# A change to a kernel

A Trainium2 kernel in raw Bass. Each change is traced through the code before it is run; then its result is given, and at the end why.

## The inputs

The reference program's inputs, by name, type and shape:

~~~text
x: float32 [4, 512, 512]
ctx_512: float32 [4, 512, 128]
L0_xattn_W0: float32 [8, 128, 64]
L0_xattn_a_self0: float32 [8, 64]
L0_xattn_a_neigh0: float32 [8, 64]
L0_xattn_b0: float32 [8, 64]
L0_xattn_W1: float32 [8, 512, 64]
L0_xattn_a_self1: float32 [8, 64]
L0_xattn_a_neigh1: float32 [8, 64]
L0_xattn_b1: float32 [8, 64]
L0_ffn_gate_w: float32 [8, 512]
L0_ffn_gate_proj: float32 [8, 352, 512]
L0_ffn_up_proj: float32 [8, 352, 512]
L0_ffn_down_proj: float32 [8, 512, 352]
L1_xattn_W_k: float32 [128, 128]
L1_xattn_b_k: float32 [128]
L1_xattn_ln_gamma: float32 [512]
L1_xattn_ln_beta: float32 [512]
L1_ffn_w_gate: float32 [512, 2048]
L1_ffn_w_up: float32 [512, 2048]
L1_ffn_w_down: float32 [2048, 512]
~~~

## The kernel

This version passes the check below. Parts that the changes do not touch are left out, as marked.

~~~python
from contextlib import ExitStack
import concourse.bass as bass
from concourse import mybir
F32 = mybir.dt.float32
F32R = mybir.dt.float32r
BF16 = mybir.dt.bfloat16
I32 = mybir.dt.int32
ALU = mybir.AluOpType
ACT = mybir.ActivationFunctionType
AX = mybir.AxisListType
P = 128
B, N, D = 4, 512, 512
T = B * N // P
TB = N // P
DC = D // P
CTX = 128
H, FO = 8, 64
E, FE = 8, 352
RE = -(-FE // P)
I = 2048
Q, RQ = I // (4 * P), 4
UNITS = Q * B
ORDER = [(b, (q - b) % Q) for b in range(B) for q in range(Q)]
# ... lines 24 to 31 stand in the diff
SLOPE = 0.2
MASK = 1e10
GAP_MIN = 65536.0
BOUND_MAX = 16000.0
LN2 = 0.6931472
EXP_SCALE = 1e-30
REAL = 2 * B * N // P + E - 1
NEXT, MORE = 16, 32
FILLED = 29
BIG = 65536.0
def load_expert(sp, rt, dram, e, gate_up=True, down=True):
    at = slice(e, e + 1) if isinstance(e, int) else bass.ds(e, 1)
    for d in range(DC if gate_up else 0):
        sp.dma_start(rt["raw_gu"][:, d], dram["moe_gu"][at, :, d].rearrange("o p k f -> (o p) k f")
                     ).then_inc(rt["ld_gu"], 16)
    for r in range(RE if down else 0):
        sp.dma_start(rt["raw_dn"][:, r], dram["moe_dn"][at, :, r].rearrange("o p n -> (o p) n")
                     ).then_inc(rt["ld_dn"], 16)
class Chain:
    def __init__(self, eng, sem):
        self.eng, self.sem, self.n = eng, sem, 0
    def link(self, ins):
        self.n += 1
        ins.then_inc(self.sem, 1)
        self.eng.wait_ge(self.sem, self.n)
def product3(eng, out, lhs_hi, lhs_lo, rhs_hi, rhs_lo, start, stop):
    eng.matmul(out, lhs_hi, rhs_lo, start=start, stop=False)
    eng.matmul(out, lhs_lo, rhs_hi, start=False, stop=False)
    return eng.matmul(out, lhs_hi, rhs_hi, start=False, stop=stop)
class Norm:
    def __init__(self, tag, sb, sem, X, ident, negh, banks, buffers=2, order=None, xn=None):
        self.order = order or [t % len(banks) for t in range(T)]
        self.X, self.ident, self.negh, self.banks, self.nb = X, ident, negh, banks, buffers
        self.stats = sb(tag + "stats", [P, TB, 6], F32)
        self.mv = sb(tag + "mean_var", [P, T, 2], F32)
        self.ve = sb(tag + "var_eps", [P, T], F32)
        self.rstd = sb(tag + "rstd", [P, T], F32)
        self.nmean = sb(tag + "minus_mean", [P, T], F32)
        self.xn = sb(tag + "xn", [P, buffers, D], F32) if xn is None else xn
        self.var_ready = sem(tag + "var_ready")
        self.rstd_ready = sem(tag + "rstd_ready")
        self.xn_ready = sem(tag + "xn_ready")
        self.turned = sem(tag + "turned")
        self.hi_done = sem(tag + "hi_done")
        self.lo_done = sem(tag + "lo_done")
    def bank(self, t):
        return self.banks[self.order[t]]
    def dve_stats(self, chain, c):
        for i in range(TB):
            ins = chain.eng.bn_stats(self.stats[:, i, :], self.X[:, TB * c + i, :])
        chain.link(ins)
        for i in range(TB):
            ins = chain.eng.bn_aggr(self.mv[:, TB * c + i, :], self.stats[:, i, :])
        chain.link(ins)
        chain.eng.tensor_scalar(self.ve[:, TB * c:TB * c + TB], self.mv[:, TB * c:TB * c + TB, 1], EPS, None,
                                ALU.add).then_inc(self.var_ready, 1)
    def pool_rstd(self, eng, c):
        eng.wait_ge(self.var_ready, c + 1)
        s = slice(TB * c, TB * c + TB)
        eng.tensor_tensor(self.rstd[:, s], self.ve[:, s], self.negh[:, 0:TB], ALU.pow).then_inc(self.rstd_ready, 1)
    def dve_stats_for_act(self, chain, c):
        for i in range(TB):
            ins = chain.eng.bn_stats(self.stats[:, i, :], self.X[:, TB * c + i, :])
        chain.link(ins)
        for i in range(TB):
            ins = chain.eng.bn_aggr(self.mv[:, TB * c + i, :], self.stats[:, i, :])
        chain.link(ins)
        s = slice(TB * c, TB * c + TB)
        chain.eng.tensor_scalar(self.nmean[:, s], self.mv[:, s, 0], -1.0, None, ALU.mult)
        chain.eng.tensor_scalar(self.ve[:, s], self.mv[:, s, 1], EPS, None, ALU.add).then_inc(self.var_ready, 1)
    def pool_rstd_for_act(self, eng, c):
        eng.wait_ge(self.var_ready, c + 1)
        s = slice(TB * c, TB * c + TB)
        eng.tensor_tensor(self.rstd[:, s], self.ve[:, s], self.negh[:, 0:TB], ALU.pow).then_inc(self.rstd_ready, 1)
        eng.wait_ge(self.rstd_ready, 2 * c + 1)
        eng.tensor_tensor(self.nmean[:, s], self.nmean[:, s], self.rstd[:, s], ALU.mult).then_inc(self.rstd_ready, 1)
    def act_norm(self, eng, t):
        if t % TB == 0:
            eng.wait_ge(self.rstd_ready, 2 * (t // TB) + 2)
        if t >= self.nb:
# ... lines 112 to 124 left out
        before = [n for n in range(t) if self.order[n] == self.order[t]]
# ... lines 126 to 232 left out
class Rank:
    J, HALF, CONST = 2 * T, T, 9
    def __init__(self, sb, sem, outer, lo, count_bank, idx_bank, tab_bank, got, index_ready, off_space, blk_space):
# ... lines 236 to 255 left out
        self.earlier = sb("earlier", [P, E, E])
# ... lines 257 to 270 left out
        self.last = sb("last", [P, 1])
# ... lines 272 to 283 left out
        self.counted, self.blk_made, self.tok_made, self.hot = (
            sem_(n) for n in ("counted", "blk_made", "tok_made", "hot"))
# ... lines 286 to 338 left out
    def pe_count(self, pe, c):
# ... lines 340 to 349 left out
        for i in range(TB):
            earlier = self.ksum[:, c, :] if i == 0 else self.keep[:, t0 + i - 1, :]
            ins = pe.matmul(columns(i), self.ones[:, :], earlier.unsqueeze(1).broadcast_to([P, TB - i, E]), start=False,
# ... lines 353 to 377 left out
    def dve_places(self, chain):
# ... lines 379 to 386 left out
        link(dve.tensor_tensor(self.earlier[:, :, :], self.blocks[:, :].unsqueeze(1).broadcast_to([P, E, E]),
                               self.before_e[:, :, :], ALU.mult))
        link(dve.tensor_reduce(self.start[:, :], self.earlier[:, :, :], AX.X, ALU.add))
# ... lines 390 to 447 left out
def gather_rows(pool, rt, ident, g, b, got, index_ready):
    at = slice(g, g + 1) if isinstance(g, int) else bass.ds(g, 1)
    pool.tensor_copy(rt["index"][b][:, :], rt["token"][:, at]).then_inc(index_ready, 1)
    pool.wait_ge(index_ready, g + 1)
    pool.tensor_tensor(rt["spacer"][:, :], ident[:, 0:1], ident[:, 0:1], ALU.mult)
    pool.indirect_dma_start(out=rt["rows"][:, b, :], out_offset=None, in_=rt["xn_dram"],
                            in_offset=bass.IndirectOffsetOnAxis(ap=rt["index"][b][:, 0:1], axis=0)).then_inc(got, 16)
# ... lines 455 to 1166 left out
                                lc.link(dve.reciprocal(den[:, :], den[:, :]))
                                dve.wait_ge(q["mixed"], n + 1)
                                lc.link(dve.tensor_scalar(z[:, bass.ds(h * FO, FO)], ps[:, 4, 0:FO], den[:, 0:1], None,
                                                          ALU.mult))
                                lc.link(dve.tensor_copy(tmp[:, 0:1], den[:, 0:1]))
                                lc.end()
                            lc = LoopChain(dve, q["chain_z"], 3 if layer == 0 else 4, t)
                            lc.link(dve.tensor_tensor(z[:, :], z[:, :], bias[:, layer, :], ALU.add))
                            dve.tensor_scalar(ez[:, :], z[:, :], 0.0, None, ALU.min).then_inc(q["z_ready"], 1)
                            dve.wait_ge(q["ez_ready"], t + 1)
                            lc.link(dve.tensor_scalar(ez[:, :], ez[:, :], -1.0, None, ALU.add))
                            if layer == 0:
                                dve.scalar_tensor_tensor(out=z[:, :], in0=z[:, :], scalar=0.0, in1=ez[:, :],
                                                         op0=ALU.max, op1=ALU.add).then_inc(q["y_ready"], 1)
                                dve.wait_ge(q["y_turned"], t + 1)
                                lc.link(dve.tensor_copy(hT[:, :, bass.ds(t * P, P)],
                                                        ps[:, 5, :].rearrange("p (m n) -> p m n", m=DC)))
                            else:
                                lc.link(dve.scalar_tensor_tensor(out=z[:, :], in0=z[:, :], scalar=0.0, in1=ez[:, :],
                                                                 op0=ALU.max, op1=ALU.add))
                                lc.link(dve.tensor_tensor(X[:, bass.ds(t, 1), :], X[:, bass.ds(t, 1), :], z[:, :], ALU.add))
                            lc.end()
        nc.clear_and_free_semaphores(sems)
        nc.all_engine_barrier()
class Units:
    def __init__(self, tag, outer, w, x_hi, x_lo):
        ps = outer["ps"]
        self.w, self.w_hi, self.w_lo, self.x_hi, self.x_lo = [], [], [], x_hi, x_lo
        for t in w:
            self.add_weights(t)
        self.GU = [ps[:, k, :] for k in range(3)]
        self.ACC = [ps[:, 3 + k, :] for k in range(3)]
        sem = outer["sem"]
        self.store = outer["w_store"].rearrange("t p s (k n) -> t p s k n", k=3)
        self.got_gu, self.got_dn, self.got_last = (
            [sem(f"{tag}{name}{r}") for r in range(RQ)] for name in ("got_gu", "got_dn", "got_last"))
        self.gates, self.products = sem(tag + "gates"), sem(tag + "products")
        self.silu, self.hid_made = sem(tag + "silu"), sem(tag + "hid_made")
        self.hid_hi_done, self.hid_lo_done = sem(tag + "hid_hi_done"), sem(tag + "hid_lo_done")
        self.acc_done, self.acc_free = sem(tag + "acc_done"), sem(tag + "acc_free")
        self.raw = outer["dram"]["ffn"]
        self.stage = [outer["raw"][:, 4 * D:6 * D]] + [outer["fresh_raw"][:, k, :] for k in range(2)]
        self.raw_got = [sem(f"{tag}raw_got{k}") for k in range(3)]
        self.raw_hi, self.raw_lo = sem(tag + "raw_hi"), sem(tag + "raw_lo")
        self.kept_gu, self.kept_dn = ([sem(f"{tag}kept_{name}{r}") for r in range(RQ)] for name in ("gu", "dn"))
        self.place = {}
        for n in range(UNITS):
            for slot in range(1, RQ + 1):
                for piece in self.pieces(n, slot):
                    self.place[piece] = len(self.place)
    @staticmethod
    def pieces(n, slot):
        down = (("down", n - 1, slot - 1),) if n - 1 in FRESH and slot <= RQ // 2 else ()
        gate_up = (("gate_up", n + 1, slot - 1),) if n + 1 in FRESH else ()
        return down + gate_up
    def piece_stage(self, piece):
        return self.stage[self.place[piece] % 3].rearrange("p (k n) -> p k n", k=2)
    def piece_tiles(self, piece):
        kind, s, i = piece
        return ((i, 0), (i, 1)) if kind == "gate_up" else ((2 * i, 2), (2 * i + 1, 2))
    def load_piece(self, sp, piece):
        kind, s, i = piece
        at, t = self.place[piece], RQ * QUARTER[s]
        if at >= 3:
            sp.wait_ge(self.raw_lo, at - 2)
        if kind == "gate_up":
            sp.dma_start(self.stage[at % 3], self.raw[t + i][:, 0:2 * D]).then_inc(self.raw_got[at % 3], 16)
        else:
            sp.dma_start(self.piece_stage(piece), self.raw[t + 2 * i:t + 2 * i + 2, :, 2 * D:3 * D].rearrange("r p n -> p r n")
                         ).then_inc(self.raw_got[at % 3], 16)
    def keep_piece(self, sp, piece):
        kind, s, i = piece
        t = RQ * QUARTER[s]
        sp.wait_ge(self.raw_lo, self.place[piece] + 1)
        if kind == "gate_up":
            sp.dma_start(self.store[t + i, :, :, 0:2, :], self.w[i][:, :, 0:2, :].bitcast(F32)).then_inc(self.kept_gu[i], 16)
        else:
            for r in (2 * i, 2 * i + 1):
                sp.dma_start(self.store[t + r, :, :, 2, :], self.w[r][:, :, 2, :].bitcast(F32)).then_inc(self.kept_dn[r], 16)
    def act_piece(self, act, piece):
# ... lines 1247 to 1258 stand in the diff
        kind, s, i = piece
        stage = self.piece_stage(piece)
        dve.wait_ge(self.raw_hi, self.place[piece] + 1)
        if kind == "gate_up":
            dve.tensor_tensor(self.w_lo[i][:, 0:2, :], stage, self.w_hi[i][:, 0:2, :].bitcast(F32), ALU.subtract
                               ).then_inc(self.raw_lo, 1)
        else:
            for k, r in enumerate((2 * i, 2 * i + 1)):
                ins = dve.tensor_tensor(self.w_lo[r][:, 2, :], stage[:, k, :], self.w_hi[r][:, 2, :].bitcast(F32),
                                         ALU.subtract)
            ins.then_inc(self.raw_lo, 1)
    @staticmethod
    def loads(s):
        return s + 1 - sum(f <= s for f in FRESH)
    def wait_gate_up(self, pe, n, r):
        s = SPLIT[n]
        if s in FRESH:
            pe.wait_ge(self.raw_lo, self.place["gate_up", s, r] + 1)
        else:
            pe.wait_ge(self.got_gu[r], 16 * self.loads(s))
    def wait_down(self, pe, n, r):
        s = SPLIT[n]
        if s in FRESH:
            pe.wait_ge(self.raw_lo, self.place["down", s, r // 2] + 1)
        elif self.down_at(n) == 2:
            pe.wait_ge(self.got_dn[r], 16 * self.loads(s))
        else:
            pe.wait_ge(self.got_last[r], 16)
    def gate_bank(self, n, r):
        return self.GU[2 * (RQ * n + r) % 3]
    def up_bank(self, n, r):
        return self.GU[(2 * (RQ * n + r) + 1) % 3]
    @staticmethod
    def down_at(n):
        return 0 if n == UNITS - 1 and FIRST[SPLIT[n]] == n else 2
    def acc(self, n, i):
        return self.ACC[(TB * n + i) % 3]
    def add_weights(self, t):
        self.w.append(t)
        self.w_hi.append(t[:, 0])
        self.w_lo.append(t[:, 1])
    def fetch_gate_up(self, pool, s, r):
# ... lines 1301 to 1307 stand in the diff
        got = self.got_dn if k == 2 else self.got_last
# ... lines 1309 to 1315 stand in the diff
    def pe_gate_up(self, pe, n, r, up_only=False):
        c = ORDER[n][0] % 2
        x_hi, x_lo = self.x_hi[c], self.x_lo[c]
        self.wait_gate_up(pe, n, r)
        for j, bank in ((0, self.gate_bank(n, r)), (1, self.up_bank(n, r)))[1 if up_only else 0:]:
            m = 2 * (RQ * n + r) + j - 3
            if m >= 0:
                pe.wait_ge((self.silu, self.hid_made)[m % 2], m // 2 + 1)
            for d in range(DC):
                w = slice(P * d, P * d + P)
                ins = product3(pe, bank, self.w_hi[r][:, j, w], self.w_lo[r][:, j, w], x_hi[:, d, :], x_lo[:, d, :],
                               d == 0, d == DC - 1)
            ins.then_inc((self.gates, self.products)[j], 1)
    def pe_down(self, pe, n, tiles):
        k = self.down_at(n)
        for r in range(RQ):
            self.wait_down(pe, n, r)
        for i in tiles:
            if TB * n + i >= 3:
                pe.wait_ge(self.acc_free, TB * n + i - 2)
            at = slice(P * i, P * i + P)
            for r in range(RQ):
                ins = product3(pe, self.acc(n, i), self.hid_hi[:, r, at], self.hid_lo[:, r, at], self.w_hi[r][:, k, :],
                               self.w_lo[r][:, k, :], r == 0, r == RQ - 1)
            ins.then_inc(self.acc_done, 1)
    def act_silu(self, act, n, r, sg):
        k = RQ * n + r
        act.wait_ge(self.gates, k + 1)
        if k >= 2:
            act.wait_ge(self.hid_made, k - 1)
        act.activation(sg[:, k % 2, :], self.gate_bank(n, r), ACT.Silu).then_inc(self.silu, 1)
    def dve_hid(self, dve, n, r, sg, out):
        k = RQ * n + r
        dve.wait_ge(self.silu, k + 1)
        dve.wait_ge(self.products, k + 1)
        dve.tensor_tensor(out, sg[:, k % 2, :], self.up_bank(n, r), ALU.mult).then_inc(self.hid_made, 1)
def moe(nc, outer, dram):
    X, ident, ps, sem, rt = (outer[k] for k in ("X", "ident", "ps", "sem", "route"))
    FP = RE * P
    kd = outer["kv"]
    with ExitStack() as ctx:
        def sb(name, shape, dt=F32):
            return ctx.enter_context(nc.sbuf_tensor("m_" + name, shape, dt))
        rows, got = rt["rows"], rt["got"]
        y = sb("y", [P, 2, D])
        xT_hi = sb("xT_hi", [P, 2, DC, P], F32R)
        xT_lo = sb("xT_lo", [P, 2, DC, P], F32R)
        sg = sb("sg", [P, 2, FE])
        hid = sb("hid", [P, 2, FP])
        hT_hi = sb("hT_hi", [P, 2, RE, P], F32R)
        hT_lo = sb("hT_lo", [P, 2, RE, P], F32R)
        GATE = [ps[:, 0, 0:FE], ps[:, 1, 0:FE]]
        UP = [ps[:, 2, 0:FE], ps[:, 3, 0:FE]]
        XB, HB = ps[:, 4, :], ps[:, 5, 0:FP]
        ACC = [ps[:, 6, :], ps[:, 7, :]]
        x_turned, x_hi_done, x_lo_done = sem("m_x_turned"), sem("m_x_hi_done"), sem("m_x_lo_done")
        gate_done, up_done, silu = sem("m_gate_done"), sem("m_up_done"), sem("m_silu")
        hid_made = sem("m_hid_made")
        h_turned, h_hi_done, h_lo_done = sem("m_h_turned"), sem("m_h_hi_done"), sem("m_h_lo_done")
        down_done = sem("m_down_done")
        early = outer["early"]
        y_done = early["y_done"] = sem("m_y_done")
        stored = early["stored"] = [sem(f"m_stored{k}") for k in range(2)]
        gu_lo, dn_lo = sem("m_gu_lo"), sem("m_dn_lo")
        keys, first_key = outer["keys"], outer["first_key"]
        pre, pre_raw = outer["pre"], outer["pre_raw"]
        kd_lo, kvT_done, kvT_made, kvT_hi_done, kvT_lo_done, kv_turned, kv_hi_done = (
            sem("kv_" + n) for n in ("lo", "T_done", "T_made", "T_hi_done", "T_lo_done", "turned", "hi_done"))
        kv_lo_done = early["kv_lo_done"]
        gamma_ld, key_sum, centred, key_scaled = (sem("kv_" + n) for n in ("gamma_ld", "sum", "centred", "scaled"))
        mean = sb("kv_mean", [P, 2])
        pre_ld, pre_kept = ([sem(f"m_pre_{name}{k}") for k in range(n)] for name, n in (("ld", 4), ("kept", 2)))
        pre_hi, pre_lo = sem("m_pre_hi"), sem("m_pre_lo")
        gu_hi, dn_hi, ld_gu, ld_dn = rt["gu_hi"], rt["dn_hi"], rt["ld_gu"], rt["ld_dn"]
        def table(eng, g):
            at = slice(g, g + 1) if isinstance(g, int) else bass.ds(g, 1)
            return eng.value_load(rt["table"][0:1, at], min_val=0, max_val=2 * MORE - 1)
        def number(entry):
            return (entry & (NEXT - 1)).with_bounds(min_val=1, max_val=E)
        def other(entry):
            return bass.ds(entry & 1, 1)
        def pipeline(eng, body):
            for g in range(1, REAL):
                body(g, (g - 1) % 4, (g - 1) // 4)
        def chunk(m):
# ... lines 1401 to 1407 stand in the diff
        def key(b, part):
            return first_key[:, part, :] if b == 0 else keys[("hi", "lo")[part]][:, b - 1, :]
        CUT, MAKE, TURN = {29: 0, 30: 1, 31: 2, 32: 3}, {30: 0, 34: 1, 36: 2, 38: 3}, {31: 0, 35: 1, 37: 2}
        def at_key(g, table):
            return (table[g],) if g in table else ()
        GAMMA, SCALE_KEY, SPLIT_KEY = 33, 35, 36
        KEY_ORDER = {1: 1, 0: 2, 2: 3, 3: 4}
        def is_last(g):
            return g == REAL - 1
        def moe_sync(sp):
            def reload(e1):
                sp.wait_ge(gu_lo, e1 + 1)
                load_expert(sp, rt, dram, e1 + 1, down=False)
                sp.wait_ge(dn_lo, e1 + 1)
                load_expert(sp, rt, dram, e1 + 1, gate_up=False)
            def body(g, j, i):
                k = j % 2
                sp.wait_ge(y_done, g + 2)
                sp.dma_start(rt["y_dram"][(g - 1) * P:g * P, :], y[:, k, :]).then_inc(stored[k], 16)
                entry = table(sp, g)
                with sp.If((entry & MORE) != 0):
                    reload((entry & (NEXT - 1)).with_bounds(min_val=1, max_val=E - 2))
                if g in LOADS:
                    load_chunk(LOADS[g])
                if g == GAMMA:
                    sp.wait_ge(pre_lo, CHUNKS)
                    sp.dma_start(outer["gamma_early"], dram["gamma"].broadcast_to([P, N])).then_inc(gamma_ld, 16)
            def load_chunk(m):
                if m >= 4:
                    sp.wait_ge(pre_lo, m - 3)
                sp.dma_start(pre_raw[:, m % 4, :], chunk(m)).then_inc(pre_ld[m % 4], 16)
            sp.wait_ge(gu_lo, 1)
            load_expert(sp, rt, dram, 1, down=False)
            sp.wait_ge(dn_lo, 1)
            load_expert(sp, rt, dram, 1, gate_up=False)
            sp.dma_start(kd["wk_raw"], dram["wkT"]).then_inc(kd["loaded"], 16)
            sp.dma_start(kd["bk"][:, :], dram["bk"]).then_inc(kd["loaded"], 16)
# ... lines 1445 to 1451 stand in the diff
            sp.wait_ge(y_done, REAL + 2)
            sp.dma_start(rt["y_dram"][(REAL - 1) * P:REAL * P, :], y[:, 0, :]).then_inc(stored[0], 16)
        def moe_gpsimd(pool):
            def split_down(e1, at):
                pool.wait_ge(dn_hi, e1 + 1)
                pool.tensor_tensor(rt["dn_w_lo"][:, at], rt["raw_dn"], rt["dn_w_hi"][:, at].bitcast(F32),
                                   ALU.subtract).then_inc(dn_lo, 1)
            def split_chunk(m):
                k = m % 2
                pool.wait_ge(pre_hi, m + 1)
                pool.tensor_tensor(pre[:, k, 1, :], pre_raw[:, m % 4, :], pre[:, k, 0, :].bitcast(F32), ALU.subtract
                                   ).then_inc(pre_lo, 1)
                pool.wait_ge(pre_lo, m + 1)
                pool.dma_start(chunk_pair(m), pre[:, k, :, :].bitcast(F32)).then_inc(pre_kept[k], 16)
            def body(g, j, i):
                if g + 3 < REAL:
                    pool.wait_ge(x_turned, g)
                    gather_rows(pool, rt, ident, g + 3, j % 4, got[j % 4], rt["index_ready"])
                entry = table(pool, g)
                with pool.If((entry & NEXT) != 0):
                    split_down(number(entry), other(entry))
                if g in SPLITS:
                    split_chunk(SPLITS[g])
            for g in range(1, 4):
                gather_rows(pool, rt, ident, g, g, got[g], rt["index_ready"])
            split_down(1, slice(1, 2))
            pipeline(pool, body)
            pool.wait_ge(gu_lo, E)
            pool.wait_ge(dn_lo, E)
            last = pool.value_load(rt["last_block"][0:1, 0:1], min_val=FILLED - 1, max_val=REAL - 1)
            for k, count in ((0, 16 * (last >> 1) + 32), (1, 16 * ((last + 1) >> 1) + 16)):
                pool.wait_ge(stored[k], count)
                pool.tensor_tensor(rt["hold"][:, k:k + 1], ident[:, 0:1], ident[:, 0:1], ALU.mult)
            for k in range(2):
                for t in range(TB):
                    j = 2 * t + k
                    pool.indirect_dma_start(out=early["pair"][j], out_offset=None, in_=rt["y_dram"],
                                            in_offset=bass.IndirectOffsetOnAxis(ap=rt["slot"][:, j:j + 1], axis=0)
                                            ).then_inc(early["fetched"][j], 16)
            for n, (t, k) in enumerate(((0, 0), (1, 0), (0, 1), (1, 1), (2, 0), (3, 0))):
                row = early["pair"][2 * t + k]
                pool.wait_ge(early["fetched"][2 * t + k], 16)
                pool.tensor_tensor(row, row, rt["weight"][:, t, k:k + 1].broadcast_to([P, N]), ALU.mult
                                   ).then_inc(early["scaled"], 1)
                pool.wait_ge(early["scaled"], n + 1)
                if k == 1:
                    pool.wait_ge(early["added"], t + 1)
                pool.tensor_tensor(X[:, t, :], X[:, t, :], row, ALU.add).then_inc(early["added"], 1)
        def moe_tensor(pe):
            def turn_rows(b, loads):
                pe.wait_ge(got[b], 16 * loads)
                for d in range(DC):
                    ins = pe.transpose(XB[:, P * d:P * d + P], rows[:, b, P * d:P * d + P], ident[:, :])
                ins.then_inc(x_turned, 1)
            def product(bank, k, w, which):
                for d in range(DC):
                    ins = product3(pe, bank[k], xT_hi[:, k, d, :], xT_lo[:, k, d, :],
                                   rt["gu_w_hi"][:, w, d, which, :], rt["gu_w_lo"][:, w, d, which, :],
                                   d == 0, d == DC - 1)
                return ins
            def key_product(b):
                pe.wait_ge(kd_lo, b + 2)
                s = slice(N * b, N * b + N)
                product3(pe, XB, kd["wk_hi"][:, :], kd["wk_lo"][:, :], kd["c_hi"][:, s], kd["c_lo"][:, s], True, True
                         ).then_inc(kvT_done, 1)
            def key_turn(b):
                if b == 0:
                    pe.wait_ge(centred, 1)
                else:
                    pe.wait_ge(kvT_made, b + 1)
                for i in range(TB):
                    ins = pe.transpose(XB[:, P * i:P * i + P], kvT(b)[:, P * i:P * i + P], ident[:, :])
                ins.then_inc(kv_turned, 1)
            def turn_hidden(g, k):
                pe.wait_ge(hid_made, g + 3)
                for r in range(RE):
                    ins = pe.transpose(HB[:, P * r:P * r + P], hid[:, k, P * r:P * r + P], ident[:, :])
                ins.then_inc(h_turned, 1)
            def down(g, k, entry):
                w = bass.ds((entry + 1) & 1, 1)
# ... lines 1532 to 1573 left out
        def moe_scalar(act):
# ... lines 1575 to 1591 left out
            def body(g, j, i):
# ... lines 1593 to 1610 left out
                if g in SPLITS:
                    chunk_hi(SPLITS[g])
# ... lines 1613 to 1618 left out
            def kvT_hi(b):
                if b >= 1:
                    for k in range(2):
                        act.wait_ge(pre_kept[k], 16 * (CHUNKS // 2))
# ... lines 1623 to 2202 left out
def ffn(nc, outer, dram, out):
    X, ps, sem, rt = (outer[k] for k in ("X", "ps", "sem", "route"))
    HN = N // 2
    with ExitStack() as ctx:
# ... lines 2207 to 2232 left out
        def ffn_sync(sp):
# ... lines 2234 to 2243 left out
            for n in range(UNITS):
                if n % Q == 1 and n > Q:
                    c = n // Q - 1
                    sp.wait_ge(u.acc_free, TB * Q * (c + 1))
# ... lines 2248 to 2253 left out
        def ffn_gpsimd(pool):
# ... lines 2255 to 2270 left out
            for n in range(1, UNITS):
                for s in new(n - 1):
                    if s >= 1 and s not in FRESH:
# ... lines 2274 to 2276 left out
                for r in range(RQ):
                    for s in new(n + 1):
                        if s not in FRESH:
# ... lines 2280 to 2285 left out
        def ffn_tensor(pe):
# ... lines 2287 to 2299 left out
            for n in range(1, UNITS):
                for r in range(RQ):
                    slot_work(6 * n + r)
                    if r == 0 and n % Q == 0:
                        pe.wait_ge(later.lo_done[1], TB * (n // Q))
# ... lines 2305 to 2475 left out
def build(nc, dram, out):
    with ExitStack() as ctx:
# ... lines 2478 to 2496 left out
        outer["w_store"] = nc.dram_tensor("w_scratch", (Q * RQ, P, 2, 3 * D), F32, kind="Internal").ap()
        route_ = outer["route"] = {
# ... lines 2499 to 2508 left out
            "index": [sb(f"moe_index{k}", [P, 1], I32) for k in range(4)],
# ... lines 2510 to 2523 left out
        with ExitStack() as kv_inputs, ExitStack() as experts:
# ... lines 2525 to 2529 left out
            with ExitStack() as split_only:
                outer["pre"] = split_only.enter_context(nc.sbuf_tensor("pre", [P, 2, 2, CW], F32R))
                outer["pre_raw"] = split_only.enter_context(nc.sbuf_tensor("pre_raw", [P, 4, CW], F32))
# ... lines 2533 to 2575 left out
def kernel(x, ctx_512, L0_xattn_W0, L0_xattn_a_self0, L0_xattn_a_neigh0, L0_xattn_b0, L0_xattn_W1,
# ... lines 2577 to 2587 left out
    def quartet_in(w):
        return w.reshape(DC, P, Q, P, RQ).transpose(2, 4, 1, 0, 3).reshape(Q * RQ, P, D)
    a = {k: np.asarray(v) for k, v in locals().items() if hasattr(v, "shape")}
    arrays = {
# ... lines 2592 to 2606 left out
        "ffn": np.concatenate([quartet_in(a["L1_ffn_w_gate"]), quartet_in(a["L1_ffn_w_up"]),
                               a["L1_ffn_w_down"].reshape(Q, P, RQ, D).transpose(0, 2, 1, 3).reshape(Q * RQ, P, D)],
# ... lines 2609 to 2619 left out
~~~

## The check

Each version is built for the chip and then run in the instruction-level simulator with its race detector on. The run must end, and the outputs must be finite and agree with the reference within bounds. A version can fail by a data race, a semaphore race, a deadlock, NaN or inf, wrong values, a read of memory that it has not written, or a refusal by the build. The simulator fills memory that was never written with NaN and refuses most reads of bytes that still belong to an earlier tile.

## Change 1, to the kernel above

~~~diff
--- before.py
+++ after.py
@@ -24,8 +24,8 @@
 SPLIT = [sum(ORDER[k][1] != ORDER[k - 1][1] for k in range(1, n + 1)) for n in range(UNITS)]
 FIRST = [SPLIT.index(s) for s in range(SPLIT[-1] + 1)]
 QUARTER = [ORDER[n][1] for n in FIRST]
-CHUNKS, CW = 2 * RQ * (Q - 1), 3 * D // 2
-FRESH = (Q - 1,)
+CHUNKS, CW = 2 * RQ * (Q - 2), 3 * D // 2
+FRESH = (Q - 2, Q - 1)
 EPS = 1e-5
 EPS_ATT = 1e-6
 SCALE = float(D) ** -0.5
@@ -1247,12 +1247,17 @@
         kind, s, i = piece
         at, stage = self.place[piece], self.piece_stage(piece)
         act.wait_ge(self.raw_got[at % 3], 16 * (at // 3) + 16)
+        earlier = FRESH.index(s)
         if kind == "gate_up":
             act.wait_ge(self.products, RQ * (FIRST[s] - 1) + i + 1)
+            if earlier:
+                act.wait_ge(self.kept_gu[i], 16 * earlier)
             act.copy(self.w_hi[i][:, 0:2, :], stage).then_inc(self.raw_hi, 1)
         else:
             act.wait_ge(self.acc_done, TB * FIRST[s])
             for k, r in enumerate((2 * i, 2 * i + 1)):
+                if earlier:
+                    act.wait_ge(self.kept_dn[r], 16 * earlier)
                 ins = act.copy(self.w_hi[r][:, 2, :], stage[:, k, :])
             ins.then_inc(self.raw_hi, 1)
     def dve_piece(self, dve, piece):
@@ -1301,7 +1306,7 @@
         if s >= 1:
             pool.wait_ge(self.products, RQ * (FIRST[s] - 1) + r + 1)
             if s > FRESH[0]:
-                pool.wait_ge(self.kept_gu[r], 16)
+                pool.wait_ge(self.kept_gu[r], 16 * len(FRESH))
         pool.dma_start(self.w[r][:, :, 0:2, :], self.store[RQ * QUARTER[s] + r, :, :, 0:2, :]).then_inc(self.got_gu[r], 16)
     def fetch_down(self, pool, s, r):
         k = self.down_at(FIRST[s])
@@ -1309,7 +1314,7 @@
         if k == 2 and s >= 1:
             pool.wait_ge(self.acc_done, TB * FIRST[s])
             if s > FRESH[0]:
-                pool.wait_ge(self.kept_dn[r], 16)
+                pool.wait_ge(self.kept_dn[r], 16 * len(FRESH))
         elif k == 0:
             pool.wait_ge(self.products, RQ * FIRST[s] + r + 1)
         pool.dma_start(self.w[r][:, :, k, :], self.store[RQ * QUARTER[s] + r, :, :, 2, :]).then_inc(got[r], 16)
@@ -1401,7 +1406,7 @@
             return dram["ffn"][m // 2][:, CW * (m % 2):CW * (m % 2) + CW]
         def chunk_pair(m):
             return outer["w_store"][m // 2][:, :, CW * (m % 2):CW * (m % 2) + CW]
-        SPLITS = {1 + 4 * m // 3: m for m in range(CHUNKS)}
+        SPLITS = {1 + 2 * m: m for m in range(CHUNKS)}
         LOADS = {g - 3: m for g, m in SPLITS.items() if g > 3}
         def kvT(b):
             return kd["c_raw"][:, N * b:N * b + N]
@@ -1445,7 +1450,7 @@
             sp.dma_start(kd["c_raw"][:, :], dram["ctxT"]).then_inc(kd["loaded"], 16)
             for k in range(2):
                 sp.sem_inc(stored[k], 16)
-            for m in range(3):
+            for m in range(2):
                 load_chunk(m)
             reload(1)
             pipeline(sp, body)
~~~

### Trace

1. The diff, hunk by hunk.
 - `FRESH` goes from (3,) to (2, 3) and `CHUNKS` from 24 to 16; `CW` is unchanged.
 - `act_piece` gains `earlier` and waits on `kept_gu[i]` and `kept_dn[r]`.
 - `fetch_gate_up` and `fetch_down` wait for 32 in place of 16.
 - `SPLITS` becomes `{1 + 2 * m: m}`, and `LOADS` follows.
 - The preload in `moe_sync` goes from 3 chunks to 2.

2. Tables. `ORDER` gives quarters 0,1,2,3 | 3,0,1,2 | 2,3,0,1 | 1,2,3,0. So `FIRST` = 0,1,2,3,5,6,7,9,10,11,13,14,15 and `QUARTER` = 0,1,2,3,0,1,2,3,0,1,2,3,0. Splits 2 and 3 are quarters 2 and 3, at units 2 and 3, so `pieces` may compare unit numbers with `FRESH`. Unit 4 shares split 3.

3. Does `w_store` still have every row before it is fetched? The moe chunks cover `m // 2` = 0..7, which are quarters 0 and 1. Rows 8..15 come from `keep_piece`, with `t = RQ * QUARTER[s]` = 8 and 12. Pool fetches only splits outside `FRESH`: 0 and 1 from the moe chunks, then 4 onward. Quarter 2 is first fetched at s = 6 and quarter 3 at s = 7, both after the waits of step 8. All rows have a writer.

4. Moe schedule. Splits fall at g = 1, 3, 5, ..., 31, inside 1..38. `LOADS` takes g > 3: m = 2 at g = 2, m = 3 at g = 4, ..., m = 15 at g = 28. The two omitted are m = 0 and 1, exactly `range(2)`. So each chunk is loaded once and in order. The slot guard `sp.wait_ge(pre_lo, m - 3)` for m = 4 at g = 6 needs chunk 0, split at g = 1; m = 15 at g = 28 needs chunk 11, split at g = 23. No cycle arises there: the split needed lies five blocks before the load.

5. Do the finishing counts agree? `pre_kept[k]` gets 8 DMAs for each parity, total 128; `kvT_hi` waits `16 * (CHUNKS // 2)` = 128. `GAMMA` at g = 33 waits `pre_lo` 16, and the last split stands at g = 31. These counts agree. The body of `chunk_hi` is left out, but its chunk numbers are still consecutive from 0.

6. Piece places. n = 1 yields gate_up of split 2 at places 0..3. n = 2 yields gate_up of split 3 at 4..7. n = 3 yields down of split 2 at 8, 9, and n = 4 down of split 3 at 10, 11. No unit has both kinds. Stage `at % 3` is reused after `raw_lo >= at - 2`: place 3 waits for place 0's subtraction, which itself waited on `raw_hi`, so both readers of the stage are done. Place 11 expects `raw_got[2]` = 64, its fourth load. The counts are right.

7. Do Act's writes at the new unit run over bytes still in use? For ("gate_up", 2, i), Act waits `products >= 4*(2-1)+i+1` = 5+i, so unit 1 has finished tile i, and PE had waited for its fetch, `got_gu` = 16 * loads(1) = 32. No keep is pending, so `earlier` is 0. For ("gate_up", 3, i), Act waits `products >= 9+i` and `kept_gu[i] >= 16`. The keep DMA reads both hi and lo of `w[i]`; Act's wait covers hi, and DVE's lo write follows through `raw_hi`. Down for split 2 waits `acc_done >= 8`, units 0 and 1; down for split 3 waits 12 plus `kept_dn[r] >= 16` for each of the two rows. The Trainium skill's page on DMA warns that only the full 16 means all data has landed when one DMA is counted; 16 is what is awaited.

8. Can two keeps in flight share a semaphore and meet a wait falsely? The second keep on `kept_gu[i]` waits `raw_lo >= place + 1` (for i = 0, 5), which needs Act's write, which needs the first full 16. So the two increments are serial: at the wait for 16 only one DMA has been issued. The same chain holds for `kept_dn[r]`: places 8, 9 precede 10, 11. Pool's wait for 32 is thus both DMAs complete. It applies for `s > FRESH[0]` = 2, and Pool's next fetch is s = 4, where both keeps exist. It protects the bytes overwritten and the store rows read later.

9. Fetch counts. `loads(4)` = 5 - 2 = 3: fetches 0, 1 and 4. `loads(6)` = 5: 0, 1, 4, 5, 6. Unit 4 takes the `FRESH` branch through `SPLIT[4]` = 3. The last split, 12, has `down_at` 0 and uses `got_last`. For s = 1, `fetch_down` waits `acc_done >= 4` with no keep, and none has been issued on its bytes. Fine.

10. Can the new Act waits hang? Act at place 4 needs keep 0, which needs `raw_lo >= 1`; place 10 needs keeps 8 and 9's rows. That closes if Sync issues keep p before it waits for a load that needs a piece behind the new wait. Loading place 7 needs `raw_lo` 5, which needs place 4 and so keep 0. An interleaving of keep k with load k + 3 has no cycle: at keep 0, Sync needs only `raw_lo` 1. Issuing every load before any keep would hang, since load 7 would precede keep 0. The order is in lines 2234 to 2243, left out, so it cannot be settled; no printed line shows the bad order.

11. Does moving pieces one unit earlier block PE? Act's piece at n = 1, slot i + 1, waits for product 4 + i. PE's `up` matmul of k waits m = 2k - 2, hence `silu >= k`, which is silu k - 1. That does not depend on Act passing the piece, provided the slot follows silu k; the call site is left out. For down 2 at n = 3, Act needs unit 1's accumulations, due during n = 2; the relation is the one split 3 has at n = 4. PE's `wait_down` of unit 2 then waits for places 8 and 9, whose stages were loaded once `raw_lo` reached 6 and 7. No cycle in the printed lines.

12. New operand legality and space. No new tensor is allocated; Act copies SBUF to SBUF into F32R as it did, and the added instructions are waits. `FRESH.index(s)` is only reached for pieces, whose s is 2 or 3. Nothing there is refused.

13. Weighing. The riskiest new access is Act overwriting `w_hi[i]` with split 3 while the keep of split 2 may still read it; `act.wait_ge(self.kept_gu[i], 16 * earlier)` closes it, and `16 * len(FRESH)` closes the later Pool fetch. The remaining doubt is Sync's hidden load and keep order, where the wrong order would be a deadlock. The counts and places are all consistent, so a pass is the forecast.

Verdict before the run: it passes the check (chance of passing: 80 in 100).

### Result

The version passed the check. It also gave the right result on a Trainium2 chip.

## Why change 1 passed

A near version failed with a data race:

~~~text
RaceCondition: Single-core race (core 0)
WRITE(f_w0) without proper synchronization with prior op READ(f_w0) that updates f_kept_dn0 to 16, but this WRITE only waited on f_kept_dn0 >= 0 since its last clear or decrement (16 increments before that are not counted). The prior op is SDMA packets on HWDGE queue of SP (qSPDynamicHW) engines 0,1,2,3,4,5,6,7,8,9,10,11,12,13,14,15 (#188 on engine 0).
[cut]
~~~

From that version to this one:

~~~diff
--- before.py
+++ after.py
@@ -1248,10 +1248,15 @@
         at, stage = self.place[piece], self.piece_stage(piece)
         act.wait_ge(self.raw_got[at % 3], 16 * (at // 3) + 16)
+        earlier = FRESH.index(s)
         if kind == "gate_up":
             act.wait_ge(self.products, RQ * (FIRST[s] - 1) + i + 1)
+            if earlier:
+                act.wait_ge(self.kept_gu[i], 16 * earlier)
             act.copy(self.w_hi[i][:, 0:2, :], stage).then_inc(self.raw_hi, 1)
         else:
             act.wait_ge(self.acc_done, TB * FIRST[s])
             for k, r in enumerate((2 * i, 2 * i + 1)):
+                if earlier:
+                    act.wait_ge(self.kept_dn[r], 16 * earlier)
                 ins = act.copy(self.w_hi[r][:, 2, :], stage[:, k, :])
             ins.then_inc(self.raw_hi, 1)
@@ -1302,5 +1307,5 @@
             pool.wait_ge(self.products, RQ * (FIRST[s] - 1) + r + 1)
             if s > FRESH[0]:
-                pool.wait_ge(self.kept_gu[r], 16)
+                pool.wait_ge(self.kept_gu[r], 16 * len(FRESH))
         pool.dma_start(self.w[r][:, :, 0:2, :], self.store[RQ * QUARTER[s] + r, :, :, 0:2, :]).then_inc(self.got_gu[r], 16)
     def fetch_down(self, pool, s, r):
@@ -1310,5 +1315,5 @@
             pool.wait_ge(self.acc_done, TB * FIRST[s])
             if s > FRESH[0]:
-                pool.wait_ge(self.kept_dn[r], 16)
+                pool.wait_ge(self.kept_dn[r], 16 * len(FRESH))
         elif k == 0:
             pool.wait_ge(self.products, RQ * FIRST[s] + r + 1)
~~~

Two fresh splits now use the same weight tiles. For split 2, `keep_piece` makes Sync copy `w[r]` out to `w_store`; one unit later `act_piece` writes split 3 into `w_hi[r]`. In the kernel before the change `FRESH` held a single split, so no second fresh write came, and Pool's later fetch waited for the one keep.

The rule comes from the code and the message: a tile may be overwritten by a compute engine, or by a DMA on another ring, only after the writer knows that the keep that reads it has finished reading; for the down rows here, the keep's own 16 is what shows that. `act.wait_ge(self.acc_done, TB * FIRST[s])` shows that PE is done, not the keep. `raw_lo` shows only that the keep may start.

The near version lacked `act.wait_ge(self.kept_dn[r], 16 * earlier)`. Its message names a READ of `f_w0` that brings `f_kept_dn0` to 16, and a WRITE that waited only for 0. The writer is not named. Likely it is Act's down copy for split 3, since Pool's fetch did wait for 16. DVE's low-part write follows Act through `raw_hi`, so the added wait covers it too.

With two keeps on each semaphore, Pool's 16 would show only the first. `16 * len(FRESH)` covers both. Pool's lines alone at 16, with Act's waits present: not run. The Trainium skill's DMA page agrees that only the full 16 means the transfer is done.

The trace in hindsight. The forecast was right. Steps 7 and 8 decided it: Act waits for 16 before split 3 overwrites the tile, and because that wait makes the two keeps serial, 16 and then 32 cannot be met by mixed increments. The near version's message reports the kind of access that step 13 called riskiest, though on the down semaphore where step 13 quotes the gate-up one.

One clause of step 10 is false: place 10 writes rows 0 and 1, so it needs keep 8 alone, and keep 9 serves place 11. The ordering argument of that step does not change. Steps 10 and 11 rested on left-out lines, the order of loads and keeps on Sync and the call sites of the pieces; the pass settles that neither hangs in this version. Step 5 left the body of `chunk_hi` open, and the pass settles that as well.

To carry over. When a change makes a second round write a tile that an outgoing DMA of the first round reads, check that the new writer, unless it is a DMA whose writes stand behind those reads on the same rings, waits for that DMA's own completion count or for another count that proves those reads done, and that later waits count every round's DMA.
